# A change to a kernel

A Trainium2 kernel in raw Bass. Each change is traced through the code before it is run; then its result is given, and at the end why.

## The inputs

The reference program's inputs, by name, type and shape:

~~~text
L0_attn_x: float32 [8, 512, 128]
L0_attn_W_q: float32 [128, 128]
L0_attn_b_q: float32 [128]
L0_attn_W_k: float32 [128, 128]
L0_attn_b_k: float32 [128]
L0_attn_W_v: float32 [128, 128]
L0_attn_b_v: float32 [128]
L0_attn_W_o: float32 [128, 128]
L0_attn_b_o: float32 [128]
L0_attn_rel_k_table: float32 [5, 8]
L0_attn_rel_v_table: float32 [5, 8]
L0_ffn_Wqkv: float32 [6, 128, 3072]
L0_ffn_q_scale: float32 [6, 64]
L0_ffn_k_scale: float32 [6, 64]
L0_ffn_Wo: float32 [6, 1024, 128]
L0_ffn_ln_g: float32 [6, 128]
L0_ffn_ln_b: float32 [6, 128]
L0_ffn_W1: float32 [6, 128, 682]
L0_ffn_b1: float32 [6, 682]
L0_ffn_W2: float32 [6, 341, 128]
L0_ffn_b2: float32 [6, 128]
~~~

## The kernel

This version passes the check below. Parts that the changes do not touch are left out, as marked.

~~~python
from contextlib import ExitStack
import numpy as np
import concourse.bass as bass
from concourse import mybir
from concourse.alu_op_type import AluOpType as ALU
F32 = mybir.dt.float32
F32R = mybir.dt.float32r
BF16 = mybir.dt.bfloat16
I32 = mybir.dt.int32
ACT = mybir.ActivationFunctionType
X = mybir.AxisListType.X
P = 128
B, N, D = 8, 512, 128
TPS = N // P
H = 16
HA = D // H
HB = 64
INNER = H * HB
W = 32
NW = P // W
PAIRS = H // 2
# ... lines 22 to 27 left out
HB1 = HB + 1
# ... lines 29 to 36 left out
def constants():
# ... lines 38 to 45 left out
    scale = (base[None, :] ** power[:, None]).astype(np.float32)
# ... lines 47 to 67 left out
def bc(ap, where, n):
    ap = ap.unsqueeze(where)
    return ap.broadcast_to([n if i == where else m for i, m in enumerate(ap.shape)])
# ... lines 71 to 128 left out
            pool.tensor_copy(rank["id_bf"][:], rank["const"][:, C_ID:C_ID + P]).then_inc(const_made, 1)
# ... lines 130 to 150 left out
def relative_attention(nc, x, const, Wq, bq, Wk, bk, Wv, bv, Wo, bo, rel_k, rel_v, state, total, rank):
    with ExitStack() as ctx:
        sb = lambda n, s, d=F32: ctx.enter_context(nc.sbuf_tensor(n, s, d))
        sem = lambda n: ctx.enter_context(nc.semaphore(n))
        G = 4
# ... lines 156 to 189 left out
        on = sb("a_on", [P, D])
        oT = sb("a_oT", [P, P])
        S = ctx.enter_context(nc.psum_tensor("a_S", [P, 4, 512], F32))
        PT = ctx.enter_context(nc.psum_tensor("a_PT", [P, 2, 512], F32))
        O = ctx.enter_context(nc.psum_tensor("a_O", [P, NG, P], F32))
        M = ctx.enter_context(nc.psum_tensor("a_M", [P, 512], F32))
# ... lines 196 to 226 left out
        on_T, oT_ready, y_mm = sem("a_on_T"), sem("a_oT_ready"), sem("a_y_mm")
        def load_parameters(sp):
# ... lines 229 to 241 left out
            for i, b in enumerate((bq, bk, bv, bo)):
                sp.dma_start(bias[:, i, :], bc(b, 0, P)).then_inc(par_in, 16)
            for i, r in enumerate((rel_k, rel_v)):
                sp.dma_start(rel[:, i, :, :], bc(r[0:3, :], 0, P)).then_inc(par_in, 16)
        norm_and_constants(nc, x, const, normed, rank, 1e-5, load_parameters)
        block = ctx.enter_context(nc.Block())
        NPAIR = TPS * PAIRS
# ... lines 249 to 265 left out
        def _(pool):
# ... lines 267 to 270 left out
            for i in range(2):
                for r in range(3):
                    pool.tensor_tensor(kv_bias[:, i, r, :].rearrange("p (h d) -> p h d", h=H),
                                       bias[:, 1 + i, :].rearrange("p (h d) -> p h d", h=H),
                                       bc(rel[:, i, r, :], 1, H), ALU.add).then_inc(bias_made, 1)
            pool.tensor_tensor(b_pad[:, 1, :], b_pad[:, 1, :], r_pad[:].broadcast_to([P, NG]), ALU.add).then_inc(bias_made, 1)
            pool.wait_ge(bias_made, 7)
            pool.tensor_tensor(b_low[:], b_pad[:], bc(part[:, 0:2], 2, NG), ALU.mult).then_inc(bias_made, 1)
            with pool.Fori(0, B) as s:
                pool.wait_ge(xT_ready, s + 1)
                pool.tensor_copy(state[:, bass.ds(s, 1), :], xT[:].unsqueeze(1)).then_inc(state_made, 1)
                pool.wait_ge(xo_in, 16 * s + 16)
                pool.tensor_tensor(xo[:], xo[:], bc(bias[:, 3, :], 1, TPS), ALU.add).then_inc(bias_made, 1)
# ... lines 284 to 286 left out
                for qt in range(TPS):
                    u = s * TPS + qt
                    pool.wait_ge(p01_ready, u + 1)
                    for i in range(2):
                        pool.tensor_tensor(pv_near[:, i, :].rearrange("p (h d) -> p h d", h=H),
                                           near[:, 3 + i, qt, :].rearrange("p (h d) -> p h d", h=H),
                                           bc(p01[:, i, :], 2, HA), ALU.mult).then_inc(pool_chain, 1)
                    pool.tensor_tensor(p_sum[:], p01[:, 0, :], p01[:, 1, :], ALU.add).then_inc(pool_chain, 1)
                    pool.wait_ge(pool_chain, 4 * u + 2)
                    pool.tensor_tensor(pv_near[:, 0, :], pv_near[:, 0, :], pv_near[:, 1, :], ALU.add).then_inc(pool_chain, 1)
        @block.tensor
        def _(pe):
# ... lines 299 to 304 left out
            def scores(s, n):
                qt, pr = divmod(n, PAIRS)
# ... lines 307 to 309 left out
                for j in range(2):
                    pe.matmul(S[:, 2 * (n % 2) + j, lo:lo + width], rank["id_bf"][:], far_mask[:, skip:],
                              start=True, stop=False, skip_group_check=True)
                for j in range(2):
                    h = 2 * pr + j
                    g, r = h // G, 32 * (h % G)
                    last = pe.matmul(S[:, 2 * (n % 2) + j, 0:P * (qt + 1)], qkT[r:r + 32, 0, g, P * qt:P * (qt + 1)],
                                     qkT[r:r + 32, 1, g, 0:P * (qt + 1)], start=False, stop=True,
                                     skip_group_check=True)
                last.then_inc(scored, 1)
            def turn_weights(s, n):
                qt = n // PAIRS
                for j in range(2):
# ... lines 323 to 325 left out
                    for kt in range(qt + 1):
                        last = pe.transpose(PT[:, j, P * kt:P * (kt + 1)],
                                            probs[:, 2 * (n % 2) + j, P * kt:P * (kt + 1)], ident)
                    last.then_inc(flipped, 1)
            def values(s, n):
                qt, pr = divmod(n, PAIRS)
                if qt and pr == 0:
                    pe.wait_ge(sums_out, s * TPS + qt)
                for j in range(2):
                    pe.wait_ge((flip_dve, flip_act)[j], s * NPAIR + n + 1)
                for kt in range(qt + 1):
                    for j in range(2):
                        h = 2 * pr + j
                        r = 32 * (h % G)
                        last = pe.matmul(O[r:r + 32, h // G, :], va[:, kt, h, :],
                                         probsT[:, n % 2, j, P * kt:P * (kt + 1)], start=(kt == 0), stop=(kt == qt),
                                         skip_group_check=True)
                last.then_inc(summed, 1)
            def turn_sums(s, qt):
# ... lines 345 to 348 left out
                for g in range(NG):
                    last = pe.matmul(M[:, 36 * g:36 * (g + 1)], sumsT[:, g, :], keep, start=True, stop=True,
                                     skip_group_check=True)
                last.then_inc(sums_turned, 1)
            def turn_output(s, qt):
                pe.wait_ge(fin, 4 * (s * TPS + qt) + 4)
                pe.transpose(M[:, TURNED], on[:], ident).then_inc(on_T, 1)
            def project_output(s, qt):
                pe.wait_ge(oT_ready, s * TPS + qt + 1)
                pe.matmul(M[:, Y], oT[:], wo[:], start=True, stop=True).then_inc(y_mm, 1)
            pe.wait_ge(bias_made, 8)
            pe.wait_ge(zeroed, 3)
            with pe.Fori(0, B) as s:
                pe.wait_ge(xa_in, 16 * s + 16)
                for t in range(TPS):
                    last = pe.transpose(PT[:, 0, P * t:P * (t + 1)], xa[:, t, :], ident)
                last.then_inc(turned, 1)
# ... lines 366 to 379 left out
                for n in range(NPAIR):
                    qt, at = divmod(n, PAIRS)
# ... lines 382 to 384 left out
                    if n:
                        values(s, n - 1)
# ... lines 387 to 392 left out
                values(s, NPAIR - 1)
# ... lines 394 to 397 left out
        def _(act):
            def weights(s, n):
                k = s * NPAIR + n
                qt, pr = divmod(n, PAIRS)
# ... lines 402 to 404 left out
                for j in range(2):
                    h = 2 * pr + j
                    act.activation(probs[:, 2 * (n % 2) + j, 0:P * (qt + 1)],
                                   S[:, 2 * (n % 2) + j, 0:P * (qt + 1)], ACT.Exp,
                                   bias=nm[:, qt % 2, h:h + 1], scale=SCALE_A).then_inc(exped, 1)
            def turn_output(s, qt):
                act.wait_ge(on_T, s * TPS + qt + 1)
                act.activation(oT[:], M[:, TURNED], ACT.Copy).then_inc(oT_ready, 1)
            def copy_sums(s, qt):
                act.wait_ge(summed, s * NPAIR + (qt + 1) * PAIRS)
                act.activation(sumsT[:], O[:], ACT.Copy).then_inc(sums_out, 1)
            with act.Fori(0, B) as s:
# ... lines 417 to 419 left out
                for i in range(2):
                    for g in range(NG):
# ... lines 422 to 427 left out
                        act.activation(lowT[:, c % 2, :], S[:, c % 2, :], ACT.Identity,
                                       bias=b_low[:, i, g:g + 1], scale=part[:, i:i + 1]).then_inc(split_ready, 1)
                weights(s, 0)
                for n in range(NPAIR):
                    k = s * NPAIR + n
                    qt, at = divmod(n, PAIRS)
# ... lines 434 to 444 left out
                    if at == PAIRS - 1:
                        act.wait_ge(d01_ready, 2 * (s * TPS + qt) + 2)
                        act.activation(p01[:], d01[:], ACT.Exp, scale=1.0).then_inc(p01_ready, 1)
# ... lines 448 to 450 left out
        def _(dve):
            def maxima(s, n):
                k = s * NPAIR + n
                qt, pr = divmod(n, PAIRS)
                hs = slice(2 * pr, 2 * pr + 2)
                dve.wait_ge(scored, k + 1)
                dve.tensor_reduce(far_max[:, qt % 2, hs], S[:, 2 * (n % 2):2 * (n % 2) + 2, 0:P * (qt + 1)],
                                  X, ALU.max).then_inc(far_maxed, 1)
# ... lines 459 to 461 left out
            def normalize(s, qt):
# ... lines 463 to 466 left out
                dve.tensor_tensor(den[:], o[:, :, HA], p_sum[:], ALU.add).then_inc(fin, 1)
                dve.tensor_tensor(num[:].rearrange("p (h d) -> p h d", h=H), o[:, :, 0:HA],
                                  pv_near[:, 0, :].rearrange("p (h d) -> p h d", h=H), ALU.add).then_inc(fin, 1)
# ... lines 470 to 472 left out
                dve.tensor_tensor(on[:].rearrange("p (h d) -> p h d", h=H),
                                  num[:].rearrange("p (h d) -> p h d", h=H), bc(rden[:], 2, HA),
                                  ALU.mult).then_inc(fin, 1)
            def add_output(s, qt):
                dve.wait_ge(y_mm, s * TPS + qt + 1)
                if qt == 0:
                    dve.wait_ge(bias_made, 8 + 1 + s)
                dve.tensor_tensor(total[:, bass.ds(s, 1), qt, :], M[:, Y].unsqueeze(1),
                                  xo[:, qt, :].unsqueeze(1), ALU.add).then_inc(seq_done, 1)
            def near_biases(s, qt):
                dve.wait_ge(near_mm, s * TPS + qt + 1)
                a, b = S[:, 2 + qt % 2, :], PT[:, qt % 2, :]
                for i, src, bia in ((0, a[:, 0:D], bias[:, 0, :]),
# ... lines 486 to 489 left out
                    dve.tensor_tensor(near[:, i, qt, :], src, bia, ALU.add).then_inc(near_ready, 1)
                dve.tensor_tensor(va[:, qt, :, 0:HA], a[:, 2 * D:3 * D].rearrange("p (h d) -> p h d", h=H),
                                  kv_bias[:, 1, 0, :].rearrange("p (h d) -> p h d", h=H),
                                  ALU.add).then_inc(near_ready, 1)
            def join_parts(s, c):
                i, g = divmod(c, NG)
                dve.wait_ge(split_ready, 2 * (2 * NG * s + c + 1))
                dve.scalar_tensor_tensor(qkT[:, i, g, :], high[:, c % 2, :].bitcast(F32), part[:, 2 + i:3 + i], lowT[:, c % 2, :],
                                         ALU.mult, ALU.add).then_inc(qkT_ready, 1)
            dve.memset(rden[:], 0.0).then_inc(seq_done, 1)
            with dve.Fori(0, B) as s:
# ... lines 501 to 504 left out
                for i in range(2):
                    dve.wait_ge(prods, 2 * s + i + 1)
                    dve.tensor_reduce(s01[:, i, :, :], prod[:, i, :, :].rearrange("p t (h d) -> p t h d", h=H),
                                      X, ALU.add).then_inc(s01_ready, 1)
                dve.wait_ge(s01_ready, 2 * s + 2)
                dve.tensor_tensor(s01[:, 1, 0, :], s01[:, 1, 0, :], near_mask, ALU.add).then_inc(sm_ready, 1)
# ... lines 511 to 516 left out
                for n in range(NPAIR):
                    k = s * NPAIR + n
                    qt, at = divmod(n, PAIRS)
# ... lines 520 to 529 left out
                    if at == PAIRS - 1:
                        dve.wait_ge(nm_ready, s * NPAIR + n + 1)
                        for i in range(2):
                            dve.scalar_tensor_tensor(d01[:, i, :], s01[:, i, qt, :], SCALE_A, nm[:, qt % 2, :],
                                                     ALU.mult, ALU.add).then_inc(d01_ready, 1)
# ... lines 535 to 538 left out
def windowed_layers(nc, Wqkv, qs, ks, Wout, ln_g, ln_b, W1, b1, W2, b2, state, total, rank, out):
    with ExitStack() as ctx:
# ... lines 541 to 544 left out
        w_out = sb("w_out", [P, PAIRS, D])
# ... lines 546 to 559 left out
        rn = sb("rn", [P, 2 * H])
        halves3 = sb("halves3", [P, 2 * H])
        half_ss, rn_tmp = sb("half_ss", [P, 2 * H]), sb("rn_tmp", [P, 2 * H])
        qT = sb("qT", [P, PAIRS, P])
        kT = sb("kT", [P, 2, PAIRS, W + P])
        va = sb("va", [P, VALUES, 2, PAIRS, HB1])
        vs = sb("vs", [P, 2, 3, PAIRS, HB1])
        m = sb("m", [P, 2, PAIRS])
        shared = sb("shared", [P, 3, INNER])
        e = shared[:, 0, :].rearrange("p (j r k) -> p j r k", j=PAIRS, r=2)
        pw = shared[:, 1, :].rearrange("p (j r k) -> p j r k", j=PAIRS, r=2)
        pT = shared[:, 2, :].rearrange("p (j q) -> p j q", j=PAIRS)
        hT = shared[:].rearrange("p a (b n) -> p (a b) n", b=2).rearrange("p (a j) n -> p a j n", a=2)
        rden = sb("rden", [P, 2, PAIRS])
        on = sb("on", [P, PAIRS, 2, HB])
        oT = sb("oT", [P, PAIRS, P])
        credit = sb("credit", [P, 48])
        zeros = sb("zeros", [P, PAIRS, W])
# ... lines 578 to 583 left out
        PS = ctx.enter_context(nc.psum_tensor("PS", [P, 8, 512], F32))
        ident = rank["const"][:, C_ID:C_ID + P]
        id_bf, mask_bf, mean_w = rank["id_bf"], rank["mask_bf"], rank["mean_w"]
        mask_q = {t: mask_bf[:, 2 * W * (t == 0):2 * W * (t == 0) + 2 * W] for t in range(TPS)}
# ... lines 588 to 593 left out
        def placed(par, w):
            return ((0, None, 1, 2), (0, 1, 2, None))[par][w]
# ... lines 596 to 601 left out
        xh_made, xl_made = sem("xh_made"), sem("xl_made")
        q_mm, k_mm, v_mm = sem("q_mm"), sem("k_mm"), sem("v_mm")
        sqq_made, sqk_made = sem("sqq_made"), sem("sqk_made")
        rq_made, rk_made = sem("rq_made"), sem("rk_made")
        ss_made = sem("ss_made")
        rn_chain, rn_more = sem("rn_chain"), sem("rn_more")
        addq_made, addk_made = sem("addq_made"), sem("addk_made")
        qn_made, kn_made = sem("qn_made"), sem("kn_made")
        carried = sem("carried")
        qt_mm, kt_mm = sem("qt_mm"), sem("kt_mm")
        qT_made, kT_made = sem("qT_made"), sem("kT_made")
        v_made = sem("v_made")
        s_mm = sem("s_mm")
        m_made = sem("m_made")
        e_made = sem("e_made")
        pw_made = sem("pw_made")
        pt_mm, pT_made = sem("pt_mm"), sem("pT_made")
        pv_begun, s_begun, carry_begun = sem("pv_begun"), sem("s_begun"), sem("carry_begun")
        pv_mm = sem("pv_mm")
        rden_made, on_made = sem("rden_made"), sem("on_made")
        ot_mm = sem("ot_mm")
        oT_made = sem("oT_made")
        y_mm = sem("y_mm")
        attn_done = sem("attn_done")
# ... lines 626 to 640 left out
        def at(T, back, n, i):
            return n * (T - back + CREDIT) + i
        def room(s, t, back=0):
            return (s * TPS + t - back) % VALUES
        def next_half(s, t):
            if t == 0:
                return s, 1
            if t == 2 and not (isinstance(s, int) and s == B - 1):
                return s + 1, 0
            return None
# ... lines 651 to 653 left out
        def halves(lay, s, half):
            return 2 * (lay * B + s) + half
        def half_free(eng, lay, s, half):
            eng.wait_ge(v_mm, 2 * (lay * (B * TPS) + s * TPS + 2 * half - 2 + CREDIT))
        def number(lay, s, t):
            return lay * (B * TPS) + s * TPS + t
        def before(s, t, n=1):
            return (s, t - n) if t >= n else (s - 1, t - n + TPS)
        def split_rest(eng, lay, s, half):
            half_free(eng, lay, s, half)
            eng.wait_ge(ffn_done, lay * B + s + 1)
            eng.wait_ge(xh_made, 2 * halves(lay, s, half) + 2)
            cols = slice(N // 2 * half, N // 2 * (half + 1))
            for n, rows in enumerate((slice(0, 64), slice(64, P))):
                if n:
                    eng.wait_ge(xl_made, 2 * halves(lay, s, half) + 1)
                eng.tensor_tensor(xl[rows, cols], half_source(s, half, rows), xh[rows, cols].bitcast(F32),
                                  ALU.subtract).then_inc(xl_made, 1)
# ... lines 672 to 675 left out
        def _(sp):
            def load_attention(lay):
                sp.dma_start(w_raw, Wqkv[bass.ds(lay, 1), :, :].rearrange("a c n -> (a c) n")).then_inc(raw_in, 16)
                sp.dma_start(w_out[:], Wout[bass.ds(lay, 1), :, :].rearrange("a (j p) d -> p (a j) d", p=P)).then_inc(wout_in, 16)
# ... lines 680 to 698 left out
            def layer(lay, prefetch):
                def slot(lay, s, t, ages):
                    T = number(lay, s, t)
                    sm, tm = before(s, t)
                    if 1 in ages:
                        sp.wait_ge(v_made, at(T, 1, 2, 2))
                        sp.wait_ge(pv_mm, at(T, 3, 2, 2))
                        now, here, last = tm % 2, room(s, t, 1), room(s, t, 2)
                        for par in range(2):
                            r = 2 * W * par
                            for to, tile, row, n in [(r, last, P - W, W)] + [(r + W, here, 0, W)]:
                                sp.dma_start(vs[to:to + n, now, 0, :, :], va[row:row + n, tile, par, :, :]).then_inc(vs_in[now], 16)
                            for w in range(1, NW):
                                k = placed(par, w)
                                if k is not None:
                                    sp.dma_start(vs[r:r + 2 * W, now, k, :, :],
                                                 va[W * (w - 1):W * (w + 1), here, par, :, :]).then_inc(vs_in[now], 16)
# ... lines 716 to 719 left out
                if prefetch:
                    sp.wait_ge(attn_done, lay * (B * TPS) + B * TPS + TPS)
# ... lines 722 to 732 left out
        def _(pool):
# ... lines 734 to 740 left out
            def layer(lay):
                pool.wait_ge(scale_in, 96 * lay + 96)
                pool.wait_ge(attn_done, lay * (B * TPS) + TPS)
                for i in range(4):
                    pool.tensor_tensor(rope[:, i, :, :],
                                       rank["const"][:, C_ROPE + i * TPS * HB:C_ROPE + (i + 1) * TPS * HB].rearrange("p (t d) -> p t d", t=TPS),
                                       bc(qk_scale[:, i, :], 1, TPS), ALU.mult).then_inc(rope_made, 1)
                def slot(lay, s, t, ages):
                    T = number(lay, s, t)
                    mine = t1[:, t % 2, :, :]
                    def add(i, roped, done):
                        pool.wait_ge(roped, at(T, 0, 2, 2))
                        pool.tensor_tensor(mine[:, i, :], mine[:, i, :], t2[:, i, :], ALU.add).then_inc(done, 1)
                    def scale(i, added, done):
                        pool.wait_ge(added, at(T, 0, 1, 1))
                        h = mine[:, i, :].rearrange("p (h d) -> p h d", h=H)
                        pool.tensor_tensor(h, h, bc(rn[:, H * i:H * (i + 1)], 2, HB), ALU.mult).then_inc(done, 1)
                    if 1 in ages:
                        pool.wait_ge(kT_made, at(T, 2, 2, 2))
                        pool.wait_ge(s_mm, at(T, 3, 1, 1))
# ... lines 761 to 778 stand in the diff
                        pool.wait_ge(cen_made, lay * B + i * 2 + a + 3)
                        pool.tensor_tensor(sqf[:, a, :], cen[:, a, :], cen[:, a, :], ALU.mult).then_inc(sqf_made, 1)
                def step(old, new):
                    if new is not None:
                        norm(new)
                norm(0)
                feed_forward(pool, step)
            with pool.Fori(0, LAYERS) as lay:
                layer(lay)
        @block.tensor
        def _(pe):
            def split_matmul(out, hi, lo, w_hi, w_lo):
                pe.matmul(out, hi, w_hi, start=True, stop=False)
                pe.matmul(out, lo, w_hi, start=False, stop=False)
                return pe.matmul(out, hi, w_lo, start=False, stop=True)
            def project(i, c, bank, t, done):
                cols = slice(INNER * i + 512 * c, INNER * i + 512 * (c + 1))
                split_matmul(PS[:, bank, :], xh[:, P * t:P * (t + 1)], xl[:, P * t:P * (t + 1)],
                             w_hi[:, cols], w_lo[:, cols]).then_inc(done, 1)
            def turn(bank, source, done):
                for j in range(4):
                    last = pe.transpose(PS[:, bank, P * j:P * (j + 1)], source(j), ident)
                last.then_inc(done, 1)
            def score_pairs(t, pairs):
                for pair in pairs:
# ... lines 804 to 810 stand in the diff
                return last
            def mix_values(s, t, c, done):
                for pair in range(4 * c, 4 * (c + 1)):
                    for par in range(2):
                        rows = slice(2 * W * par, 2 * W * (par + 1))
# ... lines 816 to 822 stand in the diff
            def slot(lay, s, t, ages):
                T = number(lay, s, t)
                (s1, tile1), (s2, tile2) = before(s, t, 1), before(s, t, 2)
                project_new, score, mix = 0 in ages, 1 in ages, 2 in ages
                roped = lambda i: lambda j: t1[:, tile1 % 2, i, P * j:P * (j + 1)]
# ... lines 828 to 847 stand in the diff
                    pe.wait_ge(kT_made, at(T, 1, 2, c + 1))
                    pe.sem_inc(s_begun, 1)
                    return score_pairs(tile1, range(4 * c, 4 * (c + 1)))
                if project_new:
                    if t % 2 == 0:
# ... lines 853 to 910 stand in the diff
                    for a in range(2):
                        variance(lay, 0, a, 6)
            def mean(lay, i, a, bank):
                pe.wait_ge(fsf_made, 2 * (lay * B + i * 2 + a) + 2)
                pe.matmul(PS[:, bank, :], mean_w[:], fsf[:, a, 0:N], start=True, stop=True).then_inc(mean_mm, 1)
            def variance(lay, i, a, bank):
                pe.wait_ge(sqf_made, lay * B + i * 2 + a + 1)
                for t in range(TPS):
                    last = pe.matmul(PS[:, bank, TPS * a + t:TPS * a + t + 1], sqf[:, a, P * t:P * (t + 1)], mean_w[:, 0:1],
                                     start=True, stop=True, skip_group_check=True)
                last.then_inc(var_mm, 1)
            def spread(lay, i, a, bank):
                pe.wait_ge(f_chain, (lay * (B // 2) + i + 1) * RN_OPS)
                for t in range(TPS):
                    last = pe.matmul(PS[:, bank, P * t:P * (t + 1)], rstd[:, TPS * a + t:TPS * a + t + 1].broadcast_to([P, P]),
                                     ident, start=True, stop=True, skip_group_check=True)
                last.then_inc(rb_mm, 1)
            def feed(lay):
                def hidden(i, a, j):
# ... lines 930 to 933 left out
                    for k, (sem_read, done) in enumerate(((gel_made, g_mm), (h_made, a_mm))):
                        bank = 2 + (6 * a + 2 * j + k) % 4
                        pe.wait_ge(sem_read, 3 * U + j + 1)
                        cols = slice(FF * (1 - k) + o, FF * (1 - k) + o + w)
                        split_matmul(PS[0:w, bank, :], w1_hi[:, cols], w1_lo[:, cols], fh[:, a, :], fl[:, a, :]).then_inc(done, 1)
                def output(i, a):
# ... lines 940 to 942 left out
                    for j, (o, w) in enumerate(FC):
                        last = pe.matmul(PS[:, (0, 6)[a], :], w2[0:w, j, :], hT[0:w, a, j, :], start=(j == 0), stop=(j == 2))
                    last.then_inc(y2_mm, 1)
                def step(old, new):
                    def both(stage, banks):
                        if new is not None:
                            for a in range(2):
                                stage(lay, new, a, banks[a])
# ... lines 951 to 962 left out
                pe.wait_ge(attn_done, lay * (B * TPS) + B * TPS + TPS)
# ... lines 964 to 975 left out
            for s in range(B):
# ... lines 977 to 979 left out
                for t in range(TPS):
                    last = pe.transpose(PS[:, 2 + s % 4, P * t:P * (t + 1)], state[:, s, 1 + P * t:1 + P * (t + 1)], ident)
                last.then_inc(out_mm, 1)
        @block.scalar
        def _(act):
            copy = lambda o, i: act.activation(o, i, ACT.Copy)
            def shift(lay, i):
                for a in range(2):
                    act.wait_ge(cen_made, lay * B + i * 2 + a + 1)
                    now = state[:, bass.ds(i * 2 + a, 1), 1:N + 1].rearrange("p a n -> p (a n)")
                    copy(fsf[0:64, a, 0:N], now[0:64]).then_inc(fsf_made, 1)
                    copy(fsf[64:P, a, 1:N + 1], now[64:P]).then_inc(fsf_made, 1)
            def split_half(lay, s, half):
                half_free(act, lay, s, half)
                act.wait_ge(ffn_done, lay * B + s + 1)
                act.wait_ge(xl_made, 2 * halves(lay, s, half))
# ... lines 996 to 998 left out
            def slot(lay, s, t, ages):
                T = number(lay, s, t)
                p = t % 2
                def weigh(c):
                    act.wait_ge(pt_mm, at(T, 3, 2, c + 1))
                    act.wait_ge(e_made, at(T, 2, 2, c + 1))
                    act.activation(pw[:, 4 * c:4 * (c + 1), :, :], e[:, 4 * c:4 * (c + 1), :, :], ACT.Exp).then_inc(pw_made, 1)
                def square(i, c, bank, projected, done):
                    act.wait_ge(projected, at(T, 0, 2, c + 1))
                    act.wait_ge(ss_made, at(T, 1, 2, i + 1))
                    act.activation(sq[:, i, 512 * c:512 * (c + 1)], PS[:, bank, :], ACT.Square).then_inc(done, 1)
                def pairs(buffer, c, bank, done):
                    copy(buffer[:, 4 * c:4 * (c + 1), :], PS[:, bank, :].rearrange("p (j q) -> p j q", j=4)).then_inc(done, 1)
# ... lines 1012 to 1067 stand in the diff
            def feed(lay):
                def step(old, new):
                    if new is not None:
                        shift(lay, new)
                    for a in range(2):
                        for j, (o, w) in enumerate(FC):
                            C = (lay * B + old * 2 + a) * 3 + j
                            act.wait_ge(g_mm, C + 1)
                            act.wait_ge(h_made, C + 1)
                            act.activation(gel[0:w, (3 * a + j) % 2, :], PS[0:w, 2 + (6 * a + 2 * j) % 4, :], ACT.Gelu,
                                           bias=b1c[0:w, 1, j:j + 1]).then_inc(gel_made, 1)
                feed_forward(act, step)
            act.wait_ge(made, 6)
# ... lines 1081 to 1091 left out
        def _(dve):
            def center(lay, i, a, bank):
# ... lines 1094 to 1096 left out
                dve.tensor_tensor(cen[:, a, :], fsf[:, a, 0:N], PS[:, bank, :], ALU.subtract).then_inc(cen_made, 1)
            def deviations(lay, i, bank):
                V = lay * (B // 2) + i
                dve.wait_ge(var_mm, lay * B + i * 2 + 2)
                dve.tensor_scalar(var[:], PS[:, bank, 0:2 * TPS], 1e-5, None, ALU.add).then_inc(f_chain, 1)
                dve.wait_ge(f_chain, V * RN_OPS + 1)
                rsqrt_steps(dve, f_chain, V * RN_OPS + 1, rstd[:], var[:], half_v[:], f_tmp[:])
            def norm(lay, i, a, bank):
# ... lines 1105 to 1107 left out
                dve.tensor_tensor(cen[:, a, :], cen[:, a, :], PS[:, bank, :], ALU.mult).then_inc(xn_made, 1)
                dve.wait_ge(xn_made, 2 * U + 1)
                dve.tensor_scalar(cen[:, a, :], cen[:, a, :], gbc[:, 0:1], gbc[:, 1:2], ALU.mult, ALU.add).then_inc(xn_made, 1)
# ... lines 1111 to 1114 left out
            def slot(lay, s, t, ages):
                T = number(lay, s, t)
                s2, tile2 = before(s, t, 2)
                p = t % 2
                def rope_half(i, c, bank, squared, turned, added, done):
                    dve.wait_ge(squared, at(T, 0, 2, c + 1))
                    dve.wait_ge(turned, at(T, 2, 2, 2))
                    dve.wait_ge(added, at(T, 1, 1, 1))
                    src = PS[:, bank, :].rearrange("p (h d) -> p h d", h=8)
                    cols = slice(512 * c, 512 * (c + 1))
                    o1 = t1[:, p, i, cols].rearrange("p (h d) -> p h d", h=8)
                    o2 = t2[:, i, cols].rearrange("p (h d) -> p h d", h=8)
                    dve.tensor_tensor(o1, src, bc(rope[:, 2 * i, t, :], 1, 8), ALU.mult)
                    dve.tensor_tensor(o2[:, :, 0:32], src[:, :, 32:64], bc(rope[:, 2 * i + 1, t, 0:32], 1, 8), ALU.mult)
                    dve.tensor_tensor(o2[:, :, 32:64], src[:, :, 0:32], bc(rope[:, 2 * i + 1, t, 32:64], 1, 8),
                                      ALU.mult).then_inc(done, 1)
                def square_sum(i, squared):
                    dve.wait_ge(squared, at(T, 0, 2, 2))
                    dve.tensor_reduce(ss[:, H * i:H * (i + 1)], sq[:, i, :].rearrange("p (h d) -> p h d", h=H),
                                      X, ALU.add).then_inc(ss_made, 1)
# ... lines 1135 to 1157 stand in the diff
                        dve.wait_ge(rden_made, 2 * (T - 2) + c + 1)
# ... lines 1159 to 1165 stand in the diff
                    dve.wait_ge(qn_made, at(T, 1, 1, 1))
                    dve.tensor_scalar(ss[:], ss[:], 1e-24, None, ALU.max).then_inc(rn_chain, 1)
                    dve.wait_ge(rn_chain, RN_FIRST * T + 1)
                    rsqrt_steps(dve, rn_chain, RN_FIRST * T + 1, rn[:], ss[:], half_ss[:], rn_tmp[:], FIRST_STEPS)
                if 2 in ages:
# ... lines 1171 to 1177 stand in the diff
                        center(lay, 0, a, 6 + a)
            def feed(lay):
                def hidden(i, a, j):
                    U = lay * B + i * 2 + a
                    o, w = FC[j]
                    dve.wait_ge(a_mm, 3 * U + j + 1)
                    dve.wait_ge(gel_made, 3 * U + j + 3)
                    dve.scalar_tensor_tensor(hT[0:w, a, j, :], PS[0:w, 2 + (6 * a + 2 * j + 1) % 4, :],
                                             b1c[0:w, 0, j:j + 1], gel[0:w, (3 * a + j) % 2, :],
                                             ALU.add, ALU.mult).then_inc(h_made, 1)
                def finish(i, a):
                    U = lay * B + i * 2 + a
                    dve.wait_ge(y2_mm, U + 1)
                    dve.wait_ge(attn_done, lay * (B * TPS) + (i * 2 + a + 1) * TPS + TPS)
                    dve.wait_ge(fsf_made, 2 * U + 2)
                    now = state[:, bass.ds(i * 2 + a, 1), 1:N + 1].rearrange("p a n -> p (a n)")
                    dve.scalar_tensor_tensor(now, PS[:, (0, 6)[a], :], b2c[:, 0:1], now, ALU.add, ALU.add).then_inc(ffn_done, 1)
                def step(old, new):
                    hidden(old, 0, 0)
                    hidden(old, 0, 1)
                    if new is not None:
                        center(lay, new, 0, 1)
                        center(lay, new, 1, 7)
                    hidden(old, 0, 2)
                    hidden(old, 1, 0)
                    if new is not None:
                        deviations(lay, new, 1)
# ... lines 1205 to 1207 left out
                    if new is not None:
                        norm(lay, new, 0, 1)
                        norm(lay, new, 1, 7)
# ... lines 1211 to 1213 left out
            tile_counts = ((v_mm, 2), (pv_mm, 2), (attn_done, 1), (oT_made, 2), (on_made, 2), (y_mm, 1), (ot_mm, 2),
                           (qt_mm, 2), (kt_mm, 2), (k_mm, 2), (q_mm, 2), (sqq_made, 2), (sqk_made, 2), (rq_made, 2),
                           (rk_made, 2), (addq_made, 1), (addk_made, 1), (ss_made, 2), (qn_made, 1), (kn_made, 1),
                           (carried, 1), (qT_made, 2), (kT_made, 2), (v_made, 2), (s_mm, 1), (e_made, 2), (pw_made, 2),
                           (pt_mm, 2), (pT_made, 2))
# ... lines 1219 to 1222 left out
            with dve.Fori(0, LAYERS) as lay:
# ... lines 1224 to 1228 left out
                split_rest(dve, lay, 0, 0)
# ... lines 1230 to 1236 left out
            for s in range(B):
                dve.wait_ge(out_mm, s + 1)
                dve.tensor_tensor(total[:, s, :, :], PS[:, 2 + s % 4, :].rearrange("p (t d) -> p t d", t=TPS),
                                  total[:, s, :, :], ALU.add).then_inc(totaled, 1)
def build(nc, x, Wq, bq, Wk, bk, Wv, bv, Wo, bo, rel_k, rel_v, Wqkv, qs, ks, Wout, ln_g, ln_b,
          W1, b1, W2, b2, const, out):
    with ExitStack() as ctx:
# ... lines 1244 to 1246 left out
        rank = {"const": sb("constants", [P, NCONST]), "id_bf": sb("id_bf", [P, P], BF16),
# ... lines 1248 to 1265 left out
~~~

## The check

Each version is built for the chip and then run in the instruction-level simulator with its race detector on. The run must end, and the outputs must be finite and agree with the reference within bounds. A version can fail by a data race, a semaphore race, a deadlock, NaN or inf, wrong values, a read of memory that it has not written, or a refusal by the build. The simulator fills memory that was never written with NaN and refuses most reads of bytes that still belong to an earlier tile.

## Change 1, to the kernel above

~~~diff
--- before.py
+++ after.py
@@ -761,18 +761,18 @@
                         pool.sem_inc(carry_begun, 1)
                         pool.tensor_copy(kT[:, 1 - t % 2, :, 0:W], kT[:, t % 2, :, P:P + W]).then_inc(carried, 1)
                     if 0 in ages:
+                        add(1, rk_made, addk_made)
                         add(0, rq_made, addq_made)
-                        add(1, rk_made, addk_made)
-                        new = next_half(s, t)
-                        if new is not None:
-                            pool.wait_ge(addk_made, at(T, 0, 1, 1))
-                            split_rest(pool, lay, *new)
-                            pool.wait_ge(xl_made, 2 * halves(lay, *new) + 2)
                         pool.wait_ge(rn_chain, RN_FIRST * (T + 1))
                         rsqrt_refine(pool, rn_more, RN_MORE * T, rn[:], half_ss[:], rn_tmp[:], halves3[:], MORE_STEPS)
                         pool.wait_ge(rn_more, RN_MORE * (T + 1))
+                        scale(0, addq_made, qn_made)
                         scale(1, addk_made, kn_made)
-                        scale(0, addq_made, qn_made)
+                        new = next_half(s, t)
+                        if new is not None:
+                            pool.wait_ge(kn_made, at(T, 0, 1, 1))
+                            split_rest(pool, lay, *new)
+                            pool.wait_ge(xl_made, 2 * halves(lay, *new) + 2)
                 attention(pool, lay, slot)
                 def norm(i):
                     for a in range(2):
@@ -804,7 +804,7 @@
                     for w in range(NW):
                         for par in range(2):
                             rows = slice(HB * par, HB * (par + 1))
-                            last = pe.matmul(PS[W * w:W * (w + 1), 4 + par, 2 * W * pair:2 * W * (pair + 1)],
+                            last = pe.matmul(PS[W * w:W * (w + 1), 2 + par, 2 * W * pair:2 * W * (pair + 1)],
                                              qT[rows, pair, W * w:W * (w + 1)],
                                              kT[rows, t % 2, pair, W * w:W * (w + 2)],
                                              start=False, stop=True, skip_group_check=True)
@@ -816,7 +816,7 @@
                         for w in range(NW):
                             k = placed(par, w)
                             v = va[rows, room(s, t), par, pair, :] if k is None else vs[rows, t % 2, k, pair, :]
-                            last = pe.matmul(PS[W * w:W * (w + 1), (2, 4)[c] + par, HB1 * (pair % 4):HB1 * (pair % 4 + 1)],
+                            last = pe.matmul(PS[W * w:W * (w + 1), (0, 2)[c] + par, HB1 * (pair % 4):HB1 * (pair % 4 + 1)],
                                              pT[rows, pair, W * w:W * (w + 1)], v, start=True, stop=True,
                                              skip_group_check=True)
                 last.then_inc(done, 1)
@@ -828,20 +828,26 @@
                 def turn_weights(c):
                     pe.wait_ge(e_made, at(T, 2, 2, 2))
                     pe.wait_ge(pw_made, at(T, 2, 2, c + 1))
-                    turn(4 + c, lambda j: pw[:, 4 * c + j, :, :].rearrange("p r k -> p (r k)"), pt_mm)
+                    turn(2 + c, lambda j: pw[:, 4 * c + j, :, :].rearrange("p r k -> p (r k)"), pt_mm)
                 def turn_q(c):
                     pe.wait_ge(qn_made, at(T, 1, 1, 1))
                     if project_new:
                         pe.wait_ge(rk_made, at(T, 0, 2, c + 1))
-                    turn(c, lambda j: roped(0)(4 * c + j), qt_mm)
+                    turn(4 + c, lambda j: roped(0)(4 * c + j), qt_mm)
                 def turn_k(c):
                     pe.wait_ge(kn_made, at(T, 1, 1, 1))
-                    if project_new:
-                        pe.wait_ge(v_made, at(T, 0, 2, c + 1))
-                    turn(6 + c, lambda j: roped(1)(4 * c + j), kt_mm)
+                    if mix:
+                        pe.wait_ge(on_made, at(T, 2, 2, 1))
+                    turn(c, lambda j: roped(1)(4 * c + j), kt_mm)
                 def turn_mixed(c):
+                    if score:
+                        pe.wait_ge(qT_made, at(T, 1, 2, c + 1))
                     pe.wait_ge(on_made, at(T, 2, 2, c + 1))
-                    turn(2 + c, lambda j: on[:, 4 * c + j, :, :].rearrange("p r d -> p (r d)"), ot_mm)
+                    turn(4 + c, lambda j: on[:, 4 * c + j, :, :].rearrange("p r d -> p (r d)"), ot_mm)
+                def mix_half(c):
+                    pe.wait_ge(pT_made, at(T, 2, 2, c + 1))
+                    pe.sem_inc(pv_begun, 1)
+                    mix_values(s2, tile2, c, pv_mm)
                 def score_half(c):
                     pe.wait_ge(carried, at(T, 1, 1, 1))
                     pe.wait_ge(qT_made, at(T, 1, 2, c + 1))
@@ -853,58 +859,56 @@
                         pe.wait_ge(xl_made, 2 * halves(lay, s, t // 2) + 2)
                     if not score:
                         pe.wait_ge(lo_made, 3 * lay + 3)
-                    if s == 0 and t in (1, 2):
-                        pe.wait_ge(rq_made, at(T, 1, 2, 2))
+                    pe.wait_ge(rq_made, at(T, 1, 2, 2))
+                    project(2, 0, 7, t, v_mm)
                     if s == 0 and t == 1:
                         pe.wait_ge(rk_made, at(T, 1, 2, 2))
-                        pe.wait_ge(v_made, at(T, 1, 2, 2))
-                    project(0, 0, 2, t, q_mm)
                 pe.wait_ge(attn_done, at(T, 3, 1, 1))
                 if project_new:
-                    project(1, 0, 0, t, k_mm)
-                    project(2, 0, 6, t, v_mm)
-                    project(0, 1, 3, t, q_mm)
-                    project(1, 1, 1, t, k_mm)
+                    project(1, 0, 4, t, k_mm)
+                    project(1, 1, 5, t, k_mm)
+                    pe.wait_ge(v_made, at(T, 1, 2, 2))
+                    project(0, 0, 6, t, q_mm)
                 if mix:
                     turn_weights(0)
                 if project_new:
-                    project(2, 1, 7, t, v_mm)
+                    pe.wait_ge(v_made, at(T, 0, 2, 1))
+                    project(0, 1, 7, t, q_mm)
                 if mix:
                     turn_weights(1)
                     pe.wait_ge(vs_in[tile2 % 2], VS_IN * (lay * (B * 2) + s2 * 2 + tile2 // 2) + VS_IN)
-                    if project_new:
-                        pe.wait_ge(rq_made, at(T, 0, 2, 2))
-                    pe.wait_ge(pT_made, at(T, 2, 2, 1))
-                    pe.sem_inc(pv_begun, 1)
-                    mix_values(s2, tile2, 0, pv_mm)
-                    pe.wait_ge(pT_made, at(T, 2, 2, 2))
-                    pe.sem_inc(pv_begun, 1)
-                    mix_values(s2, tile2, 1, pv_mm)
+                    mix_half(0)
                 if score:
                     turn_q(0)
+                    turn_q(1)
+                if mix:
+                    mix_half(1)
+                if project_new:
+                    pe.wait_ge(rq_made, at(T, 0, 2, 1))
+                    project(2, 1, 6, t, v_mm)
+                if score:
                     turn_k(0)
-                    turn_k(1)
                 if mix:
                     turn_mixed(0)
+                    turn_mixed(1)
                 if score:
+                    turn_k(1)
                     pe.wait_ge(on_made, at(T, 2, 2, 2))
                     for par in range(2):
-                        pe.matmul(PS[:, 4 + par, :], id_bf[:], bc(mask_q[tile1], 1, PAIRS),
+                        pe.matmul(PS[:, 2 + par, :], id_bf[:], bc(mask_q[tile1], 1, PAIRS),
                                   start=True, stop=False, skip_group_check=True)
-                if mix:
-                    turn_mixed(1)
-                if score:
                     score_half(0)
-                    turn_q(1)
                 if mix:
                     pe.wait_ge(oT_made, at(T, 2, 2, 2))
                     for pair in range(PAIRS):
-                        last = pe.matmul(PS[:, 0, 0:P], w_out[:, pair, :], oT[:, pair, :],
+                        last = pe.matmul(PS[:, 4, 0:P], w_out[:, pair, :], oT[:, pair, :],
                                          start=(pair == 0), stop=(pair == PAIRS - 1))
                     last.then_inc(y_mm, 1)
                 if score:
                     score_half(1).then_inc(s_mm, 1)
                 if list(ages) == [1, 2]:
+                    pe.wait_ge(v_made, at(T, 1, 2, 2))
+                    pe.wait_ge(rq_made, at(T, 1, 2, 2))
                     for a in range(2):
                         mean(lay, 0, a, 6 + a)
                 if list(ages) == [2]:
@@ -1012,56 +1016,58 @@
                 def turned_weights(c):
                     act.wait_ge(pv_mm, at(T, 3, 2, c + 1))
                     act.wait_ge(pt_mm, at(T, 2, 2, c + 1))
-                    pairs(pT, c, 4 + c, pT_made)
+                    pairs(pT, c, 2 + c, pT_made)
                 def turned_k(c):
                     act.wait_ge(s_mm, at(T, 3, 1, 1))
                     act.wait_ge(carried, at(T, 2, 1, 1))
                     act.wait_ge(kt_mm, at(T, 1, 2, c + 1))
                     copy(kT[:, 1 - p, 4 * c:4 * (c + 1), W:],
-                         PS[:, 6 + c, :].rearrange("p (j q) -> p j q", j=4)).then_inc(kT_made, 1)
+                         PS[:, c, :].rearrange("p (j q) -> p j q", j=4)).then_inc(kT_made, 1)
                 def turned_q(c):
                     act.wait_ge(s_mm, at(T, 2, 1, 1))
                     act.wait_ge(qt_mm, at(T, 1, 2, c + 1))
-                    pairs(qT, c, c, qT_made)
+                    pairs(qT, c, 4 + c, qT_made)
                 def values(c):
                     act.wait_ge(pv_mm, at(T, 3, 2, 2))
                     if s * TPS + t >= 2:
                         act.wait_ge(vs_in[p], VS_IN * (lay * (B * 2) + s * 2 + t // 2))
                     act.wait_ge(v_mm, at(T, 0, 2, c + 1))
                     copy(va[:, room(s, t), :, 4 * c:4 * (c + 1), 0:HB],
-                         PS[:, 6 + c, :].rearrange("p (j r d) -> p r j d", j=4, r=2)).then_inc(v_made, 1)
+                         PS[:, 7 - c, :].rearrange("p (j r d) -> p r j d", j=4, r=2)).then_inc(v_made, 1)
                 if 0 in ages:
-                    square(0, 0, 2, q_mm, sqq_made)
-                    square(1, 0, 0, k_mm, sqk_made)
+                    values(0)
+                    square(1, 0, 4, k_mm, sqk_made)
                 if 2 in ages:
                     weigh(0)
                 if 0 in ages:
-                    square(0, 1, 3, q_mm, sqq_made)
+                    square(1, 1, 5, k_mm, sqk_made)
                 if 2 in ages:
                     weigh(1)
                     turned_weights(0)
                 if 0 in ages:
-                    square(1, 1, 1, k_mm, sqk_made)
+                    square(0, 0, 6, q_mm, sqq_made)
                 if 2 in ages:
                     turned_weights(1)
                 if 0 in ages:
-                    values(0)
+                    square(0, 1, 7, q_mm, sqq_made)
+                if 1 in ages:
+                    turned_q(0)
+                    turned_q(1)
+                if 0 in ages:
                     values(1)
                 if 1 in ages:
-                    turned_q(0)
                     turned_k(0)
+                if 2 in ages:
+                    act.wait_ge(y_mm, at(T, 3, 1, 1))
+                    for c in range(2):
+                        act.wait_ge(ot_mm, at(T, 2, 2, c + 1))
+                        pairs(oT, c, 4 + c, oT_made)
+                if 1 in ages:
+                    turned_k(1)
                 if 0 in ages:
                     new = next_half(s, t)
                     if new is not None:
                         split_half(lay, *new)
-                if 2 in ages:
-                    act.wait_ge(y_mm, at(T, 3, 1, 1))
-                    for c in range(2):
-                        act.wait_ge(ot_mm, at(T, 2, 2, c + 1))
-                        pairs(oT, c, 2 + c, oT_made)
-                if 1 in ages:
-                    turned_q(1)
-                    turned_k(1)
                 if list(ages) == [1, 2]:
                     act.wait_ge(attn_done, lay * (B * TPS) + 2 * TPS + TPS)
                     shift(lay, 0)
@@ -1135,23 +1141,23 @@
                 if 2 in ages:
                     dve.wait_ge(s_mm, at(T, 2, 1, 1))
                     dve.tensor_reduce(m[:].rearrange("p r j -> p (r j)"),
-                                      PS[:, 4:6, :].rearrange("p r (j k) -> p (r j) k", j=PAIRS), X, ALU.max).then_inc(m_made, 1)
+                                      PS[:, 2:4, :].rearrange("p r (j k) -> p (r j) k", j=PAIRS), X, ALU.max).then_inc(m_made, 1)
                     dve.wait_ge(m_made, T - 1)
                     for c in range(2):
                         js = slice(4 * c, 4 * (c + 1))
                         dve.wait_ge(pw_made, at(T, 3, 2, c + 1))
                         dve.tensor_tensor(e[:, js, :, :].rearrange("p j r k -> p r j k"),
-                                          PS[:, 4:6, 256 * c:256 * (c + 1)].rearrange("p r (j k) -> p r j k", j=4),
+                                          PS[:, 2:4, 256 * c:256 * (c + 1)].rearrange("p r (j k) -> p r j k", j=4),
                                           bc(m[:, :, js], 3, 2 * W), ALU.subtract).then_inc(e_made, 1)
                 if 0 in ages:
-                    rope_half(0, 0, 2, sqq_made, qt_mm, addq_made, rq_made)
-                    rope_half(0, 1, 3, sqq_made, qt_mm, addq_made, rq_made)
-                    rope_half(1, 0, 0, sqk_made, kt_mm, addk_made, rk_made)
+                    rope_half(1, 0, 4, sqk_made, kt_mm, addk_made, rk_made)
+                    rope_half(1, 1, 5, sqk_made, kt_mm, addk_made, rk_made)
+                    rope_half(0, 0, 6, sqq_made, qt_mm, addq_made, rq_made)
                 if 2 in ages:
                     for c in range(2):
                         dve.wait_ge(pv_mm, at(T, 2, 2, c + 1))
                         dve.wait_ge(ot_mm, at(T, 3, 2, c + 1))
-                        bank = (2, 4)[c]
+                        bank = (0, 2)[c]
                         o = PS[:, bank:bank + 2, 0:4 * HB1].rearrange("p r (j e) -> p r j e", e=HB1)
                         js = slice(4 * c, 4 * (c + 1))
                         dve.reciprocal(rden[:, :, js], o[:, :, :, HB]).then_inc(rden_made, 1)
@@ -1159,7 +1165,7 @@
                         dve.tensor_tensor(on[:, js, :, :].rearrange("p j r d -> p r j d"), o[:, :, :, 0:HB],
                                           bc(rden[:, :, js], 3, HB), ALU.mult).then_inc(on_made, 1)
                 if 0 in ages:
-                    rope_half(1, 1, 1, sqk_made, kt_mm, addk_made, rk_made)
+                    rope_half(0, 1, 7, sqq_made, qt_mm, addq_made, rq_made)
                     square_sum(0, sqq_made)
                     square_sum(1, sqk_made)
                     dve.wait_ge(ss_made, at(T, 0, 2, 2))
@@ -1171,7 +1177,7 @@
                     dve.wait_ge(y_mm, at(T, 2, 1, 1))
                     dve.wait_ge(ffn_done, lay * B + s2 + 1)
                     now = state[:, bass.ds(s2, 1), 1 + P * tile2:1 + P * (tile2 + 1)]
-                    dve.tensor_tensor(now, PS[:, 0, 0:P].unsqueeze(1), now, ALU.add).then_inc(attn_done, 1)
+                    dve.tensor_tensor(now, PS[:, 4, 0:P].unsqueeze(1), now, ALU.add).then_inc(attn_done, 1)
                 if list(ages) == [1, 2]:
                     dve.wait_ge(addq_made, at(T, 1, 1, 1))
                     for a in range(2):
~~~

### Trace

1. The diff in order.
 - Pool slot: `add(1)` now precedes `add(0)`. `scale(0, ..., qn_made)` now precedes `scale(1, ..., kn_made)`. `split_rest` moves to the end behind a `kn_made` wait. Buffers `t1`, `t2`, `rn`, `xl`.
 - `score_pairs`: banks 4,5 become 2,3. `mix_values`: (2,4) becomes (0,2).
 - PE turns: weights 2+c, q 4+c, k c, mixed 4+c, with new waits on `on_made` and `qT_made`. New `mix_half`.
 - PE slot: order is now v0 in 7, k in 4,5, q in 6,7, v1 in 6. y moves to bank 4. The [1,2] slot gains two waits.
 - ACT: same banks, new order; `split_half` goes after `turned_k(1)`.
 - DVE: scores from 2:4, k ropes from 4,5, q ropes from 6,7, mixed from 0 and 2, y from bank 4.

2. Semaphore arithmetic. `at(T, back, n, i)` = n(T-back+CREDIT)+i, so it names the i-th increment for tile T-back. In slot T tile T is projected, T-1 scored, T-2 mixed. For T=0 the new waits on `rq_made` and `v_made` with back 1 ask for 2·CREDIT. Both names stand in `tile_counts` with 2 per tile. The crediting lines are left out, but the names and multiples agree.

3. Banks 6 and 7. v0(T) to 7 waits `rq_made, at(T,1,2,2)`: the ropes of q(T-1) have read 6 and 7, and each rope waited for ACT's square. q0(T) to 6 waits `v_made, at(T,1,2,2)`, so `values(1)` of T-1 has left 6 (`7 - c`). q1(T) to 7 waits `v_made, at(T,0,2,1)`, so `values(0)` has left 7. v1(T) to 6 waits `rq_made, at(T,0,2,1)`. In the [1,2] slot, `mean` into 6,7 has both waits. Closed.

4. Banks 4 and 5. Is k(T) written over a live y or turned tile? y of T-3 was written in slot T-1, and `attn_done, at(T,3,1,1)` covers its read. Slot T-1's `turn_mixed` was read before PE passed `oT_made` ahead of its y. At T=1 the `rk_made` wait under `s == 0 and t == 1` covers k(0); at T=2, slot 1's `score_half` waited for `qT_made`. Within a slot, `turn_q(c)` waits `rk_made`, `turn_mixed(c)` waits `qT_made`, and y waits `oT_made` 2. Closed.

5. Banks 0 to 3. `turn_weights` waits for both `e_made`, so the scores in 2,3 are read. `mix_half(1)` into 2,3 waits `pT_made` 2, after both turned copies were read. `mix_half(0)` into 0,1 follows slot T-1's `score_half`, which waited for both `kT_made`. `turn_k` waits `on_made` 1 before reusing 0,1. The mask matmul waits `on_made` 2. Does some `start=True` clear the score bits between mask and `score_half(1)`? Only y is issued in between, into bank 4. The Trainium skill's PSUM page limits the clear to the written bank and quadrants. The row tiles for par 0 and 1 still go to different banks. Closed.

6. Could queues block one another? PE full slot: v0, k0, k1, q0, weights 0, q1, weights 1, mix 0, q turns, mix 1, v1, k turn 0, mixed turns, k turn 1, mask, score 0, y, score 1. ACT: values 0, square k0, weigh 0, square k1, weigh 1, pT 0, square q0, pT 1, square q1, qT 0 and 1, values 1, kT 0, oT, kT 1, split. PE's q1 needs values 0, which needs only v0 and older tiles. PE's v1 needs the q0 rope, whose square comes before `turned_q` on ACT. DVE does k0, k1, q0 ropes, then the mixed outputs, then q1: its `pv_mm` waits need mix 1, which needs `rk_made` 2 and `pT_made` 2, both already possible. `turned_k(1)` follows oT on ACT, and PE issues k turn 1 after the mixed turns and before the y that waits for oT. No cycle.

7. `xh`/`xl` reuse. `half_free` counts on v as the last projection of a tile. The new order still ends with v1 (`project(2, 1, 6, t, v_mm)`), so q and k reads precede the second `v_mm`. At s=1, t=0 the new half is (1,1), which overwrites tiles 2,3 of sequence 0; the bound covers tile 3. Pool's split waits for ACT's `xh_made`, and ACT's split does not depend on that Pool split. Closed.

8. `t1` and `t2`. `rope_half` waits for the turn of T-2 and for the same i's add of T-1, so exchanging the adds leaves each pair covered. Closed.

9. `rn`. Writers: DVE `rsqrt_steps(dve, ..., rn[:], ss[:], ...)` and Pool `rsqrt_refine`. Readers: Pool `scale(0)` reads columns 0:16 and `scale(1)` reads 16:32. What keeps DVE in slot T from rewriting `rn` before Pool has scaled k of T-1? The line in front is `dve.wait_ge(qn_made, at(T, 1, 1, 1))`. Before the change `scale(0)` with `qn_made` came last on Pool, so this wait stood for both scales. Now Pool issues `scale(0, addq_made, qn_made)` and then `scale(1, addk_made, kn_made)`. The increment of `qn_made` says nothing about the later instruction.

10. Does another path order `scale(1)` of T-1 before DVE's write in slot T? With T=1:
 - DVE's ropes wait on squares of tile 1, turns of tile -1 (credit), and `addk_made`/`addq_made` of tile 0. Pool increments both adds before the scales.
 - The squares come from ACT behind `k_mm`/`q_mm`. PE projects k and q before it waits for `kn_made` in `turn_k(0)`.
 - `ss_made` is DVE's own.
 
 With T=10, a full slot:
 - DVE also waits `pv_mm` 2 of tile 8. PE has waited `qn_made` of tile 9 in `turn_q` by mix 1, but meets `kn_made` of tile 9 only in `turn_k(0)`, later.
 - `ot_mm, at(T,3,...)` and `s_mm, at(T,2,...)` belong to slot 9, whose `turn_k` waited for `kn_made` of tile 8.
 - PE's `xl_made` wait at tile 10 (t=2) is for the half Pool split in slot 8 (t=0), so it orders only `kn` of tile 8.
 - `carried` of tile 9 follows `scale(1)` of tile 9 on Pool, but PE meets it in `score_half`, too late for this write.
 
 At T=31 the same list holds. No path exists in any projecting slot after the first of a layer.

11. Is it a real overlap in bytes? `ss`, `rn`, `half_ss` and `rn_tmp` are passed whole; the output has 2H columns, so 16:32 is included. `half_ss` and `rn_tmp` are safe: Pool's own `rn_more` wait ends their use before `scale(0)`. Only `rn` is exposed. The inner lines of `rsqrt_steps` are left out, but its call names only `rn_chain`, DVE's chain, and the output must be written for the result Pool refines. The Trainium skill's overview says the engines run in parallel and order each other only through semaphores, so the read by Pool and the write by DVE are unordered.

12. Weighing. Bank moves, counts and queue order all close; the remaining fault is the write-after-read on `rn[:, 16:32]`, first met at tile 1 against tile 0's `scale(1)`. It lacks an ordering on every schedule, even where timing would usually keep the values right. The forecast is a race report between Pool's k scale and DVE's `rsqrt_steps` on `rn`.

Verdict before the run: it fails with a data race (chance of passing: 6 in 100).

### Result

The version failed with a data race.

~~~text
RaceCondition: Single-core race (core 0)
WRITE(rn) without proper synchronization with prior op READ(rn) which is Pool instruction #201, but this WRITE is only synchronized with Pool instructions through #200.
Prior Instruction I-3744 :  PL TensorTensor wait:S[addk_made]>=R[Pool_tmp_3739] out=[dt.float32@t1_set+1024:[[4096, 128], [1, 1024]]] in=[dt.float32@t1_set+1024:[[4096, 128], [1, 1024]], dt.float32@rn_set+16:[[32, 128], [1, 16], [0, 64]]] op=AluOpType.mult  update:S[kn_made]++1
Current Instruction I-16395 : DVE TensorScalarPtr wait:S[rn_chain]>=R[DVE_tmp_16392] out=[dt.int32@rn_set:[[32, 128], [1, 32]]] in=[dt.int32@ss_set:[[32, 128], [1, 32]], 1] op0=AluOpType.arith_shift_right reverse0=False op1=AluOpType.bypass reverse1=False apply_transpose=False is_tensor_scalar_addr=False is_scalar_tensor_tensor=False is_tensor_tensor_scan=False negate_second_output=False  update:S[rn_chain]++1
~~~

## Trying a fix

Steps 9 to 11 found this. Pool #201 is `scale(1)`, reading `rn` from column 16 and incrementing `kn_made`; DVE I-16395 writes all 32 columns of `rn`, synchronized only through Pool #200. DVE must wait for `kn_made`, now the later count.

~~~diff
--- before.py
+++ after.py
@@ -1170,5 +1170,5 @@
                     square_sum(1, sqk_made)
                     dve.wait_ge(ss_made, at(T, 0, 2, 2))
-                    dve.wait_ge(qn_made, at(T, 1, 1, 1))
+                    dve.wait_ge(kn_made, at(T, 1, 1, 1))
                     dve.tensor_scalar(ss[:], ss[:], 1e-24, None, ALU.max).then_inc(rn_chain, 1)
                     dve.wait_ge(rn_chain, RN_FIRST * T + 1)
~~~

`kn_made` comes from the last Pool instruction that reads `rn` for a tile, and `scale(0)` is earlier in the same queue, so one wait covers both reads. `kn_made` counts one per tile and stands in `tile_counts`, so T=0 meets its credit. Pool's `scale(1)` of T-1 needs nothing from DVE's slot T, so no cycle arises. The remaining risk is a second fault hidden behind this one, such as a bank or `xl` reuse; the traced paths appear closed. Chance of passing: 84 in 100.

The patched version passed the check.

The patched version passed, so the run confirms that waiting on `kn_made` cures the race; it was not run on a chip. The patch gives up the overlap of `scale(1)` with DVE's chain and keeps all of change 1. The `tensor_scalar` on `ss` behind the wait does not touch `rn`, so holding it back as well is not needed for the race. That T=0 meets its credit for `kn_made` rests on crediting lines that are left out. The cause says "DVE must wait for `kn_made`", but that is one choice: exchanging the two `scale` lines on Pool back would, by the code, also mend it, at the cost of a part of the change (not run).

## Why change 1 failed

The deciding rule is that a wait on an increment attached to a compute instruction covers that instruction and the compute that precedes it on that engine, never a later one; the code and the message bear it out. Before change 1, `scale(0)` was last on Pool, so `qn_made` stood for both scales.

The Trainium skill's architecture page says engines run in parallel and synchronize only through semaphores, so a chip is exposed to wrong k scales too (not run).

The trace in hindsight. The forecast was right, and by the reported cause. Step 9 decided it; step 10 closed the other paths and step 11 the byte overlap.

Step 2 rested on left-out crediting lines, and step 11 on the unprinted body of `rsqrt_steps`. The message settles step 11: the write covers all 32 columns of `rn`, and so the ones that the k scale reads. The pass of the patched version agrees with steps 3 to 8 on bank moves and queue order, in the simulator only. The trace named no second fault, and the run showed none.

To carry over. When two instructions on one engine that increment different semaphores are exchanged, find every wait on the one that used to be last and check whether it also guarded the other's reads or writes of a shared buffer.
